# A change to a kernel

A Trainium2 kernel in raw Bass. Each change is traced through the code before it is run; then its result is given, and at the end why.

## The inputs

From the reference program:

~~~python
kernel_name = 'mk_adaln_d2_jaxref_r8_0af8b9'
~~~

The reference program's inputs, by name, type and shape:

~~~text
L0_attn_x: float32 [4, 1024, 128]
L0_attn_qkv_w: float32 [128, 384]
L0_attn_qkv_b: float32 [384]
L0_attn_out_w: float32 [128, 128]
L0_attn_out_b: float32 [128]
L0_attn_proj: float32 [16, 8, 64]
L0_ffn_Wr: float32 [128, 64]
L0_ffn_br: float32 [64]
L0_ffn_Wup: float32 [64, 128, 32]
L0_ffn_bup: float32 [64, 32]
L0_ffn_Wgate: float32 [64, 128, 32]
L0_ffn_bgate: float32 [64, 32]
L0_ffn_Wdown: float32 [64, 32, 128]
L0_ffn_bdown: float32 [64, 128]
L0_c: float32 [4, 128]
L0_wmod: float32 [128, 768]
L1_attn_W_qkv: float32 [384, 128]
L1_attn_W_out: float32 [128, 128]
L1_attn_b_out: float32 [128]
L1_ffn_w_gate: float32 [352, 128]
L1_ffn_w_up: float32 [352, 128]
L1_ffn_w_down: float32 [128, 352]
L1_c: float32 [4, 128]
L1_wmod: float32 [128, 768]
~~~

## The kernel

This version passes the check below. Parts that the changes do not touch are left out, as marked.

~~~python
from contextlib import ExitStack
import concourse.bass as bass
from concourse import mybir
F32 = mybir.dt.float32
F16 = mybir.dt.float16
BF16 = mybir.dt.bfloat16
U32 = mybir.dt.uint32
ALU = mybir.AluOpType
ACT = mybir.ActivationFunctionType
AX = mybir.AxisListType
ds = bass.ds
P = 128
NB = 4
L = 1024
T = NB * L
# ... lines 16 to 19 left out
E, HH = 64, 32
GS, NG = 64, T // 64
BUDGET = NG * 16
EBLK = E * HH // P
FS = 32768.0
LN_EPS = 1e-5
FIRST = 1
I_FF = 352
# ... lines 28 to 30 left out
    def __init__(self, eng, sem, turn=None, per=0, first=0):
        self.eng, self.sem, self.turn, self.per, self.n, self.first = eng, sem, turn, per, 0, first
# ... lines 33 to 50 left out
    step(nc.vector.tensor_reduce(mx, blocks(src), AX.X, ALU.max, apply_absolute_value=True))
# ... lines 52 to 54 left out
    return nc.vector.scalar_tensor_tensor(blocks(w["xn"][:, 0:n]), blocks(src), 1.0 - 2.0 ** -24,
                                          by_block(w["rc"][:, 0:n // 16]), ALU.mult, ALU.mult)
# ... lines 57 to 61 left out
    xn, m = w["xn"][:, 0:n], w["m"][:, 0:n]
# ... lines 63 to 67 left out
    xn = w["xn"][:, 0:n]
# ... lines 69 to 75 left out
def program(nc, x, qkv_w, qkv_b, out_w, out_b, proj, Wr, br, Wup, bup, Wgate, bgate, Wdown, bdown,
            c0, wmod0, W_qkv1, W_out1, b_out1, w_gate, w_up, w_down, c1, wmod1, out):
    hidden = nc.dram_tensor("hidden", (P, T // ST, EBLK // 2 * 3, ST), F32, kind="Internal").ap()
# ... lines 79 to 81 left out
    with ctx:
        def sb(name, shape, dt=F32):
            return ctx.enter_context(nc.sbuf_tensor(name, shape, dt))
        def scoped(stage):
# ... lines 86 to 98 left out
            def sem(name):
                taken.append(stage.enter_context(nc.semaphore(name)))
                return taken[-1]
            stage.callback(clear)
            return sem, stand
        banks = ctx.enter_context(nc.psum_tensor("bank", [P, 8, ST], F32))
        bank = [banks[:, i, :] for i in range(8)]
        XT = sb("XT", [P, T])
        Hhi, Hlo = sb("Hhi", [P, T], F16), sb("Hlo", [P, T], F16)
        ident = sb("ident", [P, P])
# ... lines 109 to 141 left out
        with ExitStack() as tmp:
            sem, stand = scoped(tmp)
            def tb(name, shape, dt=F32):
                return tmp.enter_context(nc.sbuf_tensor("prep_" + name, shape, dt))
# ... lines 146 to 150 left out
            sq = [tb(f"sq{i}", [P, ST]) for i in range(2)]
            rs, hf = ([tb(f"{n}{i}", [P, ST]) for i in range(4)] for n in ("rs", "hf"))
# ... lines 153 to 166 left out
            with nc.allow_non_contiguous_dma("small transposed weights"), nc.Block() as block:
                @block.sync
                def _(sp):
                    def load(which, dst, src):
                        sp.dma_start(dst, src).then_inc(s_[which], 16)
                        n_load[which] += 16
# ... lines 173 to 293 left out
                        nc.vector.tensor_tensor(xn[u][:], cen[u % 3], rs[u % 4][:], ALU.mult).then_inc(s_["xn"], 1)
# ... lines 295 to 335 left out
        SORTED_RUN = L // 2
# ... lines 337 to 346 left out
        def compare_exchange(dst, src, size, flip):
# ... lines 348 to 350 left out
            first, second = a[:, :, 0:m], a[:, :, m:size]
# ... lines 352 to 356 left out
        def sort_local(dve, a, stepped, base, pads, scores_in, first, last):
            held = HELD if a == 2 else None
            own = slice(a * SORTED_RUN, (a + 1) * SORTED_RUN)
# ... lines 360 to 367 left out
        class Router:
            def __init__(self, tag, tmp, sem):
                def tb(name, shape):
                    return tmp.enter_context(nc.sbuf_tensor(f"{tag}_{name}", shape, F32))
# ... lines 372 to 429 left out
                nc.vector.tensor_tensor(self.xn[:], self.xn[:], self.rs[:], ALU.mult).then_inc(self.s["xn"], 1)
# ... lines 431 to 433 left out
            def h_low(self, dve, s, u):
                own = slice(s * ST, (s + 1) * ST)
                dve.wait_ge(*self.done(u, "hi"))
                dve.wait_ge(*self.done(u, "h"))
                nc.vector.tensor_tensor(Hlo[:, own], self.hf[:], Hhi[:, own], ALU.subtract).then_inc(self.s["lo"], 1)
# ... lines 439 to 461 left out
        def causal_attention():
            NCH, NU = T // P, T // ST
            with ExitStack() as tmp:
                sem, stand = scoped(tmp)
                def tb(name, shape):
                    return tmp.enter_context(nc.sbuf_tensor("att_" + name, shape, F32))
# ... lines 468 to 478 left out
                pads = [sorting[:, i * SORTED_RUN:(i + 1) * SORTED_RUN] for i in range(2)]
# ... lines 480 to 493 left out
                rt = Router("att_rt", tmp, sem)
# ... lines 495 to 498 left out
                SORTS = {}
                for a, counts in enumerate(([6, 6, 6, 6, 6, 5, 5, 5], [8, 8, 8, 7, 7, 7], [7, 6, 6, 6])):
                    first = 0
# ... lines 502 to 505 left out
                MERGES = {26: (0, 5), 27: (5, 5)}
                stand(dma=list(s_load.values()))
                with nc.allow_non_contiguous_dma("small transposed weights"), nc.Block() as block:
                    @block.sync
                    def _(sp):
                        def load(which, dst, src):
                            sp.dma_start(dst, src).then_inc(s_load[which], 16)
                            n_load[which] += 16
# ... lines 514 to 545 left out
                    def _(pe):
# ... lines 547 to 656 left out
                        def chunk(t):
# ... lines 658 to 673 left out
                            if ph == 3:
                                if s + 1 < NU:
                                    pe.wait_ge(s_["vd"], FIRST + s + 2)
                                if s > 0:
                                    pe.wait_ge(*rt.logits_taken(s - 1))
# ... lines 679 to 804 left out
                    def _(dve):
                        def values(s):
# ... lines 807 to 811 left out
                            nc.vector.scalar_tensor_tensor(
                                v1[:, s % 2, :, :, 0:HD], psM.rearrange("p (c h e) -> p c h e", h=NH, e=HD), 1.0 / WS,
                                bv[:].rearrange("p (h e) -> p h e", e=HD).unsqueeze(1).to_broadcast([P, 4, NH, HD]),
                                ALU.mult, ALU.add).then_inc(s_["vd"], 1)
# ... lines 816 to 831 left out
                        def divide(t):
# ... lines 833 to 835 left out
                            nc.vector.tensor_scalar(den[:], res[:, :, HD], 1e-6, None, ALU.add).then_inc(s_["den"], 1)
# ... lines 837 to 842 left out
                        def add_x(s):
                            cols = slice(s * ST, (s + 1) * ST)
                            dve.wait_ge(s_["yd"], FIRST + s + 1)
                            nc.vector.tensor_tensor(XT[:, cols], XT[:, cols], yt[:], ALU.add).then_inc(s_["xu"], 1)
                        def sort(t, part):
                            if t in SORTS:
                                a, first, n = SORTS[t]
# ... lines 850 to 852 left out
                            if t in MERGES:
                                first, n = MERGES[t]
# ... lines 855 to 910 left out
                        def chunk(t):
# ... lines 912 to 932 left out
                            if ph == 2:
# ... lines 934 to 937 left out
                                if s > 0:
                                    rt.less_maximum(dve, psM, s - 1)
                            if ph == 3 and s > 0:
                                rt.take_scores(dve, psX[0], s - 1, s - 1)
                            weights(t)
                        values(0)
                        for t in range(NCH):
# ... lines 945 to 955 stand in the diff
            psC, psV = bank[7], bank[6]
            s_W, s_hh, s_dn = ([sem(f"ex_{n}{j}") for j in range(4)] for n in ("W", "hh", "dn"))
            s_pg = [[sem(f"ex_pg{i}{part}") for part in "ab"] for i in range(2)]
            s_pp = sem("ex_pp")
            s_D, s_dd, s_rec, s_y, s_x = (sem("ex_" + n) for n in ("D", "dd", "rec", "y", "x"))
            s_cen, s_sq, s_var, s_ln, s_rs, s_xn, s_h, s_hi, s_lo = (
                sem("ex_" + n) for n in ("cen", "sq", "var", "ln", "rs", "xn", "h", "hi", "lo"))
            def upto(eng, s, n):
                if not isinstance(n, int) or n > 0:
                    eng.wait_ge(s, FIRST + n)
            def tiles(eng, tile):
                tile(0, 0, 0, None)
                route_done(eng, 1)
                with eng.Fori(0, NB - 1) as r:
# ... lines 970 to 993 stand in the diff
                        for part in range(2):
                            pool.wait_ge(s_pg[j % 2][part], 16 + 16 * (t * 2 + j // 2 + 1))
                            u, g = (pg[j % 2][:, 3 * part + i, :] for i in (1, 2))
                            nc.gpsimd.tensor_tensor(u, u, g, ALU.mult).then_inc(s_pp, 1)
            def on_pe(pe):
# ... lines 999 to 1003 left out
                def variance(t):
                    upto(pe, s_sq, t + 1)
                    nc.tensor.matmul(psV[:, :], mean_w[:], sq[:], start=True, stop=True).then_inc(s_var, 1)
                def tile(t, j, b, before):
# ... lines 1008 to 1010 left out
                    for k in range(EBLK + AHEAD):
# ... lines 1012 to 1024 left out
                        if k >= AHEAD:
                            n = k - AHEAD
                            upto(pe, s_hh[n % 4], t * 4 + n // 4 + 1)
                            nc.tensor.matmul(psY[j][:, :], Wd[:, n, :], hh[n % 4][:], start=False,
                                             stop=n == EBLK - 1).then_inc(s_dn[n % 4], 1)
# ... lines 1030 to 1039 left out
            def on_act(act):
                def normal(t, b):
                    upto(act, s_cen, t + 1)
                    nc.scalar.activation(sq[:], psC[:, :], ACT.Square).then_inc(s_sq, 1)
                    upto(act, s_var, t + 1)
                    nc.scalar.activation(rs[:], psV[:, :], ACT.Ln, bias=eps_ln[:]).then_inc(s_ln, 1)
                    upto(act, s_ln, t + 1)
                    nc.scalar.activation(rs[:], rs[:], ACT.Exp, scale=-0.5).then_inc(s_rs, 1)
                    upto(act, s_xn, t + 1)
                    act.nop(nofuse=True)
                    nc.scalar.activation(Hhi[:, ds(t * ST, ST)], xn[:], ACT.Identity,
                                         bias=mod[:, 1, 0, ds(b, 1)],
                                         scale=mod[:, 1, 1, ds(b, 1)]).then_inc(s_hi, 1)
# ... lines 1053 to 1058 left out
            def on_dve(dve):
                def normalise(t, b):
                    upto(dve, s_rs, t + 1)
                    upto(dve, s_hi, t)
                    nc.vector.tensor_tensor(xn[:], psC[:, :], rs[:], ALU.mult).then_inc(s_xn, 1)
                    upto(dve, s_xn, t + 1)
                    upto(dve, s_lo, t)
                    nc.vector.tensor_scalar(hf[:], xn[:], mod[:, 1, 1, ds(b, 1)], mod[:, 1, 0, ds(b, 1)],
                                            ALU.mult, ALU.add).then_inc(s_h, 1)
                def h_low(t):
                    own = ds(t * ST, ST)
                    upto(dve, s_hi, t + 1)
                    upto(dve, s_h, t + 1)
                    nc.vector.tensor_tensor(Hlo[:, own], hf[:], Hhi[:, own], ALU.subtract).then_inc(s_lo, 1)
                def tile(t, j, b, before):
                    cols = ds(t * ST, ST)
                    for k in range(EBLK):
                        four, i = k // 4, k % 4
                        if i in (0, 2):
                            dve.wait_ge(s_pg[four % 2][i // 2], 16 + 16 * (t * 2 + four // 2 + 1))
# ... lines 1079 to 1088 left out
                        if k in (2, 4, 6, 8):
                            part = slice((k // 2 - 1) * P, k // 2 * P)
                            upto(dve, s_dd, t + 1)
                            nc.vector.reciprocal(rec[1][:, part], rec[0][:, part]).then_inc(s_rec, 1)
# ... lines 1093 to 1096 left out
                        if before is None:
                            beside(dve, k)
                    upto(dve, s_rec, t * 4 + 4)
                    upto(dve, s_dn[3], t * 4 + 4)
                    nc.vector.tensor_tensor(y[:], psY[j][:, :], rec[1][:], ALU.mult).then_inc(s_y, 1)
                    upto(dve, s_y, t + 1)
                    nc.vector.scalar_tensor_tensor(XT[:, cols], y[:], mod[:, 0, 5, ds(b, 1)],
                                                   XT[:, cols], ALU.mult, ALU.add).then_inc(s_x, 1)
# ... lines 1105 to 1111 stand in the diff
            ROUNDS = len(SHIFTS)
            AT_LOCAL, AT_HALF, AT_SWAP = 32, 45, 72
            BY_DVE = AT_SWAP + 10
            IN_ROUNDS, AHEAD = 14, 12
            NU_, NGT, NM, NOFF = 9, 6, 4, 4
            put_off = lambda m: m % 2 == 1
            puts = lambda m: m // 2
            kept = lambda m: m - m // 2
            copies = lambda m: puts(min(m, BY_DVE)) + max(m - BY_DVE, 0)
            slot = lambda m: m % EBLK // 2 * 3 + m % 2
            W = T // 2
            with ExitStack() as tmp:
                sem, stand = scoped(tmp)
                def tb(name, shape, dt=F32):
                    return tmp.enter_context(nc.sbuf_tensor("so_" + name, shape, dt))
                other = tb("other", [P, W])
                gmin = tb("gmin", [P, 32])
                kk, th = tb("kk", [P, 16]), tb("th", [P, 16])
                bits = tb("bits", [P, 8, 16], U32)
                cmp_, cnt = tb("cmp", [P, 16, 32], BF16), tb("cnt", [P, 16], F16)
                ok = tb("ok", [P, 16])
                key = [keys, tb("key1", [P, W])]
# ... lines 1134 to 1140 stand in the diff
                cg, cg16, need = tb("cg", [P, 1]), tb("cg16", [P, 1], F16), tb("need", [P, 1])
                ends, nd = tb("ends", [P, 16], F16), tb("nd", [P, 16])
                below = tb("below", [P, P], F16)
                same_half = tb("same_half", [P, P], F16)
                first_half = tb("first_half", [P, P], F16)
                same_e = tb("same_e", [P, P], F16)
                swap = tb("swap", [P, P], F16)
                ug = tb("ug", [P, NU_ + NGT, ST])
                u, g = [ug[:, i, :] for i in range(NU_)], [ug[:, NU_ + i, :] for i in range(NGT)]
                off = [tb(f"off{i}", [P, 2, ST]) for i in range(NOFF)]
                made = [tb(f"made{i}", [P, ST]) for i in range(NM)]
                psU, psG = bank[1:4], bank[4:7]
                s_U, s_G, s_u, s_g, s_made = (sem(f"so_{n}") for n in ("U", "G", "u", "g", "made"))
                s_store = [sem(f"so_store{i}") for i in range(NM)]
                s_off = [sem(f"so_off{i}") for i in range(NOFF)]
                fhi, flo = tb("fhi", [P, W], F16), tb("flo", [P, W], F16)
# ... lines 1157 to 1164 stand in the diff
                pads = [tb(f"pad{i}", [P, SORTED_RUN]) for i in range(2)]
                s_sort, s_held = sem("so_sort"), sem("so_held")
                def gate_taken(eng, m):
                    if m >= BY_DVE or m >= 0 and put_off(m):
                        eng.wait_ge(s_g, FIRST + copies(m + 1))
                    elif m >= 0:
                        eng.wait_ge(s_made, FIRST + kept(m + 1))
                PIECES = ((0, ST), (ST, W))
                s_P, s_F = sem("so_P"), sem("so_F")
                def choose(dve, i):
                    first, end = PIECES[i]
                    chunks = slice(first // P, end // P)
                    nc.vector.tensor_tensor(other[:, first:end].rearrange("p (c t) -> p c t", t=P),
                                            key[0][:, first:end].rearrange("p (c t) -> p c t", t=P),
                                            nd[:, chunks].unsqueeze(2).to_broadcast([P, (end - first) // P, P]),
                                            ALU.is_le).then_inc(s_le, 1)
                def scores(dve, i):
                    cols = slice(*PIECES[i])
                    dve.wait_ge(s_le, FIRST + i + 1)
                    nc.vector.tensor_tensor(other[:, cols], other[:, cols], from_v[:, cols], ALU.mult).then_inc(s_fd, 1)
                def low_parts(dve, i):
                    cols = slice(*PIECES[i])
                    dve.wait_ge(s_f, FIRST + i + 1)
                    nc.vector.scalar_tensor_tensor(flo[:, cols], other[:, cols], FS, fhi[:, cols], ALU.mult,
                                                   ALU.subtract).then_inc(s_fl, 1)
                def high_parts(act, i):
                    cols = slice(*PIECES[i])
                    act.wait_ge(s_fd, FIRST + i + 1)
                    nc.scalar.activation(fhi[:, cols], other[:, cols], ACT.Identity, scale=FS).then_inc(s_f, 1)
                def to_experts(pe, n):
                    i = 0 if n < 2 else 1
                    pe.wait_ge(s_f, FIRST + i + 1)
                    pe.wait_ge(s_fl, FIRST + i + 1)
# ... lines 1198 to 1208 left out
                def taken(act, n):
                    act.wait_ge(s_P, FIRST + n + 1)
                    nc.scalar.copy(F2[:, n * ST:(n + 1) * ST], bank[6 + n % 2]).then_inc(s_F, 1)
                def beside(eng, k):
                    if eng is nc.vector:
# ... lines 1214 to 1217 left out
                        if k == 7:
                            low_parts(eng, 1)
                    elif k >= EBLK - 4:
                        to_experts(eng, k - EBLK + 6)
                def route_done(eng, what):
                    if eng is nc.sync:
                        for i in range(NM):
# ... lines 1225 to 1234 stand in the diff
                            eng.wait_ge(s_g, FIRST + copies(ITEMS))
                            to_experts(eng, 0)
                            to_experts(eng, 1)
# ... lines 1238 to 1245 stand in the diff
                    @block.gpsimd
                    def _(pool):
                        step = Chain(pool, s_pc, first=FIRST)
                        for m in (below, same_half, first_half, same_e, swap, zero32):
                            step(nc.gpsimd.memset(m[:], 0.0))
                        step(nc.gpsimd.iota(kk[:], pattern=[[1, 16]], base=0, channel_multiplier=0,
# ... lines 1252 to 1254 left out
                        for h, o in ((a, z), (z, a)):
                            step(nc.gpsimd.memset(same_half[h, h], 1.0))
                            step(nc.gpsimd.memset(below[h, h], 1.0))
                            step(nc.gpsimd.affine_select(out=below[h, h], in_=below[h, h], compare_op=ALU.is_gt,
                                                         fill=0.0, base=0, pattern=[[1, E]], channel_multiplier=-1))
                            step(nc.gpsimd.memset(swap[h, o], 1.0))
                            step(nc.gpsimd.affine_select(out=swap[h, o], in_=swap[h, o], compare_op=ALU.is_equal,
                                                         fill=0.0, base=0, pattern=[[-1, E]], channel_multiplier=1))
                            step(nc.gpsimd.memset(same_e[h, :], 1.0))
                            step(nc.gpsimd.affine_select(out=same_e[h, :], in_=same_e[h, :], compare_op=ALU.is_equal,
# ... lines 1265 to 1271 stand in the diff
                            i = kept(m)
                            pool.wait_ge(s_g, FIRST + copies(m + 1))
                            pool.wait_ge(s_store[i % NM], 16 + 16 * (i // NM))
                            nc.gpsimd.tensor_tensor(made[i % NM][:], u[i % NU_][:], g[(i - kept(BY_DVE)) % NGT][:],
                                                    ALU.mult).then_inc(s_made, 1)
                        ex_pool(pool)
                    @block.scalar
                    def _(act):
# ... lines 1280 to 1283 left out
                        for m in range(ITEMS):
                            k, n = m % EBLK, m - BY_DVE
                            act.wait_ge(s_U, FIRST + m + 1)
                            if put_off(m):
                                i = puts(m)
                                act.wait_ge(s_off[i % NOFF], 16 + 16 * (i // NOFF))
                                to_u, to_g = off[i % NOFF][:, 0, :], off[i % NOFF][:, 1, :]
                            else:
                                i = kept(m)
                                if i >= NU_:
                                    act.wait_ge(s_made, FIRST + i - NU_ + 1)
                                to_u, to_g = u[i % NU_], g[(i - kept(BY_DVE)) % NGT]
                            nc.scalar.activation(to_u, psU[m % 3][:, :], ACT.Silu, bias=bu[:, k:k + 1],
                                                 scale=1.0 / WS).then_inc(s_u, 1)
                            if n >= 0 or put_off(m):
                                act.wait_ge(s_G, FIRST + m + 1)
                                act.wait_ge(s_u, FIRST + m + 1)
                                if not put_off(m) and kept(m) - kept(BY_DVE) >= NGT:
# ... lines 1302 to 1311 stand in the diff
                        high_parts(act, 1)
                        for n in range(2, T // ST):
                            taken(act, n)
                        ex_act(act)
                    @block.sync
                    def _(sp):
                        def store(first, last):
                            for m in range(first, last):
                                tile = hidden[:, m // EBLK, :, :]
                                if put_off(m):
                                    i = puts(m)
                                    sp.wait_ge(s_g, FIRST + copies(m + 1))
                                    sp.dma_start(tile[:, slot(m):slot(m) + 2, :], off[i % NOFF][:]).then_inc(
                                        s_off[i % NOFF], 16)
                                else:
# ... lines 1327 to 1336 stand in the diff
                    def _(pe):
                        rt.centre(pe, bank[0], LAST, 0)
                        rt.variance(pe, bank[7], 0)
                        def up_and_gate(first, last):
                            for m in range(first, last):
                                tile, k = m // EBLK, m % EBLK
                                cols, w = slice(tile * ST, tile * ST + ST), slice(k * P, k * P + P)
                                if m > 2:
                                    pe.wait_ge(s_u, FIRST + m - 2)
                                split_mm(nc, psU[m % 3][:, :], Wu[0][:, w], Wu[1][:, w], Hhi[:, cols],
                                         Hlo[:, cols]).then_inc(s_U, 1)
                                gate_taken(pe, m - 3)
                                split_mm(nc, psG[m % 3][:, :], Wg[0][:, w], Wg[1][:, w], Hhi[:, cols],
                                         Hlo[:, cols]).then_inc(s_G, 1)
# ... lines 1351 to 1353 left out
                        at = BY_DVE + AHEAD
                        up_and_gate(2, at)
                        pe.wait_ge(s_pc, FIRST + N_MASKS)
                        pe.wait_ge(*rt.done(0, "td"))
                        for r in range(ROUNDS):
                            pe.wait_ge(s_cnt, FIRST + r + 1)
# ... lines 1360 to 1363 left out
                            at += n
                        pe.wait_ge(s_eq, FIRST + 1)
                        nc.tensor.matmul(bank[0][:, 0:32], ones16[:], gt[:], start=True, stop=True)
                        nc.tensor.matmul(bank[0][:, 32:64], first_half[:], eq[:], start=True, stop=True)
                        nc.tensor.matmul(bank[0][:, 64:96], below[:], eq[:], start=True, stop=True)
                        nc.tensor.matmul(bank[0][:, 96:128], same_half[:], eq[:], start=True, stop=True).then_inc(s_pe, 1)
# ... lines 1370 to 1379 stand in the diff
                        ex_pe(pe)
                    @block.vector
                    def _(dve):
                        def rest(first, last):
                            sort_local(dve, 2, s_held, FIRST - HELD, pads, (), first, last)
                        n = HELD
# ... lines 1386 to 1394 left out
                        def products(n):
                            nonlocal made_n
                            for m in range(made_n, made_n + n):
# ... lines 1398 to 1402 left out
                                dve.wait_ge(s_store[i % NM], 16 + 16 * (i // NM))
                                nc.vector.scalar_tensor_tensor(made[i % NM][:], psG[m % 3][:, :], bg[:, k:k + 1],
                                                               u[i % NU_][:], ALU.add, ALU.mult).then_inc(s_made, 1)
# ... lines 1406 to 1415 left out
                        cur, at = key[0], 0
                        def exchange(size, flip, cols=slice(0, W)):
                            nonlocal cur, at
                            at = 1 - at
# ... lines 1420 to 1434 left out
                        nc.vector.tensor_tensor(key[0][0:E, :], key[1][0:E, :], other[0:E, ::-1], ALU.max)
                        step(nc.vector.tensor_tensor(key[0][E:P, :], key[1][E:P, :], other[E:P, ::-1], ALU.min))
                        cur, at = key[0], 0
                        m = W
                        while m > GS:
# ... lines 1440 to 1446 stand in the diff
                        for r in range(ROUNDS):
                            step(nc.vector.tensor_tensor(th[:].bitcast(U32), lo.bitcast(U32).to_broadcast([P, 16]),
                                                         bits[:, r, :], ALU.bitwise_or))
                            step(nc.vector.tensor_tensor(cmp_[:], G.unsqueeze(1).to_broadcast([P, 16, 32]),
                                                         th[:].unsqueeze(2).to_broadcast([P, 16, 32]), ALU.is_ge))
                            nc.vector.tensor_reduce(cnt[:], cmp_[:], AX.X, ALU.add).then_inc(s_cnt, 1)
# ... lines 1453 to 1460 left out
                        step(nc.vector.tensor_reduce(h01[:], bank[0][:, 0:64], AX.X, ALU.add))
                        step(nc.vector.tensor_tensor_scan(cum[:], bank[0][:, 96:128], zero32[:], 0.0, ALU.add, ALU.add))
                        step(nc.vector.tensor_tensor(cum[:], cum[:], bank[0][:, 96:128], ALU.subtract))
                        step(nc.vector.scalar_tensor_tensor(pre, bank[0][:, 64:96], h01[:], cum[:], ALU.add, ALU.add))
                        step(nc.vector.scalar_tensor_tensor(pre, pre, float(BUDGET), eq[:], ALU.is_lt, ALU.mult))
# ... lines 1466 to 1486 stand in the diff
                        nc.vector.tensor_scalar(nd[E:P, :], bank[0][E:P, 176:192], -1.0, need[E:P, :], ALU.mult, ALU.add)
                        nc.vector.tensor_scalar(nd[0:E, 1:16], bank[0][0:E, 176:191], -1.0, need[0:E, :], ALU.mult, ALU.add)
                        step(nc.vector.tensor_scalar(nd[0:E, 0:1], need[0:E, :], 1.0, None, ALU.mult))
                        step(nc.vector.tensor_scalar(nd[:], nd[:], 0.0, None, ALU.max))
                        choose(dve, 0)
# ... lines 1492 to 1495 left out
        def linear_attention(H32):
            EPS = 1e-6
            NT, CH = T // ST, ST // P
            with ExitStack() as tmp:
                sem, stand = scoped(tmp)
                def tb(name, shape):
                    return tmp.enter_context(nc.sbuf_tensor("la_" + name, shape, F32))
# ... lines 1503 to 1507 left out
                at, ot = ([tb(f"{n}{j}", [P, ST]) for j in range(2)] for n in ("at", "ot"))
                sq, rs, xn = (tb(n, [P, ST]) for n in ("sq", "rs", "xn"))
                names = ("one", "kv", "k", "v", "acc", "q", "qd", "kvd", "kT", "kTd", "M", "Md", "nd", "dn", "rd", "at",
                         "t", "ot", "x", "cen", "sq", "var", "ln", "rs", "xn", "h")
                s_ = {n: sem("la_" + n) for n in names}
                psKV, psQ, psA, psN, psS, psT, psC = bank[0:2], bank[2], bank[3], bank[4], bank[5], bank[6], bank[7]
                def upto(eng, name, n):
                    if n > 0:
                        eng.wait_ge(s_[name], FIRST + n)
# ... lines 1517 to 1520 left out
                with nc.Block() as block:
# ... lines 1522 to 1526 left out
                    def _(pe):
# ... lines 1528 to 1548 left out
                        def turned(b):
                            upto(pe, "kvd", b + 1)
                            upto(pe, "dn", 2 * b)
                            nc.tensor.transpose(psS[:, 0:P], kv[b % 2][:, 0:P], ident[:]).then_inc(s_["kT"], 1)
# ... lines 1553 to 1577 left out
                        def variance(t):
# ... lines 1579 to 1581 left out
                            nc.tensor.matmul(psQ, mean_w[:], sq[:], start=True, stop=True).then_inc(s_["var"], 1)
# ... lines 1583 to 1620 left out
                    def _(act):
# ... lines 1622 to 1635 left out
                        def square(t):
                            upto(act, "cen", t + 1)
                            upto(act, "var", t)
                            nc.scalar.activation(sq[:], psC, ACT.Square).then_inc(s_["sq"], 1)
                        def inverse_root(t):
                            upto(act, "var", t + 1)
                            upto(act, "xn", t)
                            nc.scalar.activation(rs[:], psQ, ACT.Ln, bias=eps_ln[:]).then_inc(s_["ln"], 1)
                            upto(act, "ln", t + 1)
                            nc.scalar.activation(rs[:], rs[:], ACT.Exp, scale=-0.5).then_inc(s_["rs"], 1)
# ... lines 1646 to 1678 left out
                    def _(dve):
                        def keys(g):
                            upto(dve, "v", g + 1)
                            upto(dve, "acc", g - 3)
                            nc.vector.tensor_scalar(kt[g % 4][:], psKV[g % 2].rearrange(
                                "p (i a e) -> p i a e", i=2, a=2)[:, :, 0, :], 0.0, WS * EPS, ALU.max,
                                ALU.add).then_inc(s_["k"], 1)
                        def queries(t):
                            upto(dve, "q", t + 1)
                            nc.vector.tensor_scalar(qT[:, t * ST:(t + 1) * ST], psQ, 0.0, WS * EPS, ALU.max,
                                                    ALU.add).then_inc(s_["qd"], 1)
# ... lines 1690 to 1698 left out
                        def divide(t):
# ... lines 1700 to 1706 left out
                            nc.vector.tensor_tensor(at[t % 2][:].rearrange("p (c e) -> p c e", e=P),
                                                    psN.rearrange("p (c e) -> p c e", e=P),
                                                    rd[:].unsqueeze(2).to_broadcast([P, CH, P]),
                                                    ALU.mult).then_inc(s_["at"], 1)
                        def add_x(t):
                            own = slice(t * ST, (t + 1) * ST)
                            upto(dve, "ot", t + 1)
                            nc.vector.tensor_tensor(XT[:, own], XT[:, own], ot[t % 2][:], ALU.add).then_inc(s_["x"], 1)
                        def normalise(t):
                            upto(dve, "rs", t + 1)
                            upto(dve, "h", t)
                            nc.vector.tensor_tensor(xn[:], psC, rs[:], ALU.mult).then_inc(s_["xn"], 1)
# ... lines 1719 to 1744 left out
        def fp4_network():
            CH = ST // P
            NT = T // ST
            with ExitStack() as tmp:
                sem, stand = scoped(tmp)
                def tb(name, shape, dt=F32):
                    return tmp.enter_context(nc.sbuf_tensor("ff_" + name, shape, dt))
# ... lines 1752 to 1777 left out
                with nc.Block() as block:
                    @block.tensor
                    def _(pe):
# ... lines 1781 to 1798 left out
                        def hidden_back(t, k, ps):
# ... lines 1800 to 1803 left out
                            for c in range(CH):
                                at = c * I_FF + k * P
# ... lines 1806 to 1969 left out
                            nc.gpsimd.tensor_tensor(w["xn"][:], w["xn"][:], w["m"][:], ALU.subtract).then_inc(s_grid, 1)
                            pool.wait_ge(s_grid, FIRST + t + 1)
                            upto(pool, s_T3, t * 3)
                            nc.gpsimd.tensor_tensor(blocks(hq[:]), blocks(w["xn"][:]), by_block(w["sc"][:]),
                                                    ALU.mult).then_inc(s_hq, 1)
# ... lines 1975 to 2007 left out
~~~

## The check

Each version is built for the chip and then run in the instruction-level simulator with its race detector on. The run must end, and the outputs must be finite and agree with the reference within bounds. A version can fail by a data race, a semaphore race, a deadlock, NaN or inf, wrong values, a read of memory that it has not written, or a refusal by the build. The simulator fills memory that was never written with NaN and refuses most reads of bytes that still belong to an earlier tile.

## Change 1, to the kernel above

~~~diff
--- before.py
+++ after.py
@@ -945,11 +945,11 @@
                             chunk(t)
                         divide(NCH - 1)
                         add_x(NU - 1)
-        def experts(sem, ug, spare, route_done, beside):
+        def experts(sem, ug, at, spare, route_done, beside):
             NT, AHEAD, NJ = T // ST, 2, EBLK // 4
-            pg = [ug[:, 6 * i:6 * i + 6, :] for i in range(2)]
+            pg = [ug[:, at[i]:at[i] + 6, :] for i in range(2)]
             parts = (slice(0, 3), slice(3, 6))
-            rec, y = [ug[:, 12, :], ug[:, 13, :]], ug[:, 14, :]
+            rec, y = [ug[:, at[2], :], ug[:, at[3], :]], ug[:, at[4], :]
             hh = spare[4:8]
             sq, rs, xn, hf = spare[0:4]
             psW, psY, psD = bank[0:4], bank[4:6], bank[6]
@@ -970,24 +970,24 @@
                     tile(r * 2 + 1, 1, r, r)
                     tile(r * 2 + 2, 0, r + 1, r)
                 tile(NT - 1, 1, NB - 1, NB - 1)
+            def load(sp, t, j, part):
+                own = parts[part]
+                sp.dma_start(pg[j % 2][:, own, :], hidden[:, ds(t, 1), 6 * j + own.start:6 * j + own.stop, :].rearrange(
+                    "p t k c -> p (t k) c")).then_inc(s_pg[j % 2][part], 16)
             def on_sp(sp):
-                def load(t, j, part):
-                    own = parts[part]
-                    sp.dma_start(pg[j % 2][:, own, :], hidden[:, ds(t, 1), 6 * j + own.start:6 * j + own.stop, :].rearrange(
-                        "p t k c -> p (t k) c")).then_inc(s_pg[j % 2][part], 16)
                 def buffer_used(t, j, part):
                     for i in (2 * part, 2 * part + 1):
                         sp.wait_ge(s_hh[i], FIRST + t * 4 + j + 1)
-                route_done(sp, load)
+                route_done(sp, 0)
                 with sp.Fori(0, NT - 1) as t:
                     for j in range(NJ):
                         for part in range(2):
                             buffer_used(t, j, part)
-                            load(t + (j + 2) // NJ, (j + 2) % NJ, part)
+                            load(sp, t + (j + 2) // NJ, (j + 2) % NJ, part)
                 for j in range(NJ - 2):
                     for part in range(2):
                         buffer_used(NT - 1, j, part)
-                        load(NT - 1, j + 2, part)
+                        load(sp, NT - 1, j + 2, part)
             def on_pool(pool):
                 for t in range(NT):
                     for j in range(NJ):
@@ -1105,7 +1105,7 @@
                 tiles(dve, tile)
                 normalise(NT - 1, NB - 1)
                 h_low(NT - 1)
-            return on_sp, on_pe, on_act, on_dve, on_pool, s_pg[0] + s_pg[1]
+            return on_sp, on_pe, on_act, on_dve, on_pool, load, s_pg[0] + s_pg[1]
         def route():
             ITEMS = T // ST * EBLK
             SHIFTS = (27, 23, 19, 15, 11, 7, 3, 0)
@@ -1134,7 +1134,8 @@
                 gt, eq, sel = tb("gt", [P, 32], F16), tb("eq", [P, 32], F16), tb("sel", [P, 32], F16)
                 h01, ne, lo_s, cum = tb("h01", [P, 1]), tb("ne", [P, 1]), tb("lo", [P, 1]), tb("cum", [P, 32])
                 zero32 = tb("zero32", [P, 32])
-                vv, v = tb("vv", [P, 2]), tb("v", [P, 1])
+                vh, v_1, vr, v = tb("vh", [P, 1]), tb("v_1", [1, E]), tb("vr", [1, P]), tb("v", [P, 1])
+                v_row, v_col = bank[7][0:1, 192:192 + P], bank[7][:, 192 + P:193 + P]
                 from_v = tb("from_v", [P, W])
                 scr = bank[7]
                 G, lo, pre, gm, chosen = (scr[:, 32 * i:32 * i + n] for i, n in enumerate((32, 1, 32, 32, 32)))
@@ -1157,8 +1158,8 @@
                 s_pc, s_dve, s_top = sem("so_pc"), sem("so_dve"), sem("so_top")
                 s_sw, s_cnt, s_tot = sem("so_sw"), sem("so_cnt"), sem("so_tot")
                 s_eq, s_pe, s_sel, s_ne = (sem("so_" + n) for n in ("eq", "pe", "sel", "ne"))
-                s_fl, s_fd, s_vh, s_vo, s_cg, s_cgt, s_ends, s_ofs, s_f, s_le = (
-                    sem("so_" + n) for n in ("fl", "fd", "vh", "vo", "cg", "cgt", "ends", "ofs", "f", "le"))
+                s_fl, s_fd, s_vh, s_vo, s_cg, s_cgt, s_ends, s_ofs, s_f, s_le, s_sorted, s_vr = (
+                    sem("so_" + n) for n in ("fl", "fd", "vh", "vo", "cg", "cgt", "ends", "ofs", "f", "le", "sorted", "vr"))
                 N_MASKS = 22
                 last, LAST = NB - 1, T // ST - 1
                 rt = Router("so_rt", tmp, sem)
@@ -1225,10 +1226,6 @@
                             eng.wait_ge(s_store[i], 16 + 16 * (kept(ITEMS) // NM))
                         for i in range(NOFF):
                             eng.wait_ge(s_off[i], 16 + 16 * (puts(ITEMS) // NOFF))
-                        what(0, 0, 0)
-                        what(0, 0, 1)
-                        what(0, 1, 0)
-                        what(0, 1, 1)
                     elif eng is nc.tensor:
                         if what == 0:
                             eng.wait_ge(s_u, FIRST + ITEMS)
@@ -1238,8 +1235,19 @@
                         eng.wait_ge(s_F, FIRST + (1 if what == 0 else T // ST))
                     elif eng is nc.vector and what == 0:
                         eng.wait_ge(s_made, FIRST + kept(ITEMS))
-                ex_sp, ex_pe, ex_act, ex_dve, ex_pool, s_pg = experts(
-                    sem, ug, [t[:] for t in (rt.sq, rt.rs, rt.xn, pads[0], *made)],
+                        for i in range(NM):
+                            eng.wait_ge(s_store[i], 16 + 16 * (kept(ITEMS) // NM))
+                AT = (1, 7, 13, 14, 0)
+                def first_loads(sp, i):
+                    for j in range(2):
+                        for part in range(2):
+                            slots = range(AT[j] + 3 * part, AT[j] + 3 * part + 3)
+                            if i == max(max(n for n in range(kept(ITEMS)) if n % NU_ == k) if k < NU_ else
+                                        max(n for n in range(kept(BY_DVE), kept(ITEMS))
+                                            if (n - kept(BY_DVE)) % NGT == k - NU_) for k in slots):
+                                ex_load(sp, 0, j, part)
+                ex_sp, ex_pe, ex_act, ex_dve, ex_pool, ex_load, s_pg = experts(
+                    sem, ug, AT, [t[:] for t in (rt.sq, rt.rs, rt.xn, pads[0], *made)],
                     route_done, beside)
                 stand(dma=s_store + s_off + s_pg)
                 with nc.allow_low_precision("counts up to 2048, exact in float16"), nc.Block() as block:
@@ -1265,7 +1273,7 @@
                                                          fill=0.0, base=0, pattern=[[0, 2], [-1, E]],
                                                          channel_multiplier=1))
                         assert step.n == N_MASKS
-                        pool.wait_ge(s_cnt, FIRST + 1)
+                        pool.wait_ge(s_sorted, FIRST + 1)
                         for m in range(BY_DVE, ITEMS):
                             if put_off(m):
                                 continue
@@ -1302,10 +1310,6 @@
                                     act.wait_ge(s_made, FIRST + kept(m) - NGT + 1)
                                 nc.scalar.activation(to_g, psG[m % 3][:, :], ACT.Identity,
                                                      bias=bg[:, k:k + 1]).then_inc(s_g, 1)
-                            if n == AHEAD + IN_ROUNDS - 1:
-                                act.wait_ge(s_vh, FIRST + 1)
-                                act.dma_start(vv[0:E, 1:2], vv[E:P, 0:1]).then_inc(s_vo, 16)
-                                act.dma_start(vv[E:P, 1:2], vv[0:E, 0:1]).then_inc(s_vo, 16)
                         high_parts(act, 0)
                         for n in range(2):
                             taken(act, n)
@@ -1327,10 +1331,16 @@
                                     i = kept(m)
                                     sp.wait_ge(s_made, FIRST + i + 1)
                                     sp.dma_start(tile[:, slot(m), :], made[i % NM][:]).then_inc(s_store[i % NM], 16)
+                                    if first > 0:
+                                        first_loads(sp, i)
                         store(0, AT_SWAP)
                         sp.wait_ge(s_top, FIRST + 1)
                         sp.dma_start(other[0:E, :], key[1][E:P, :]).then_inc(s_sw, 16)
                         sp.dma_start(other[E:P, :], key[1][0:E, :]).then_inc(s_sw, 16)
+                        for i in range(NM):
+                            sp.wait_ge(s_store[i], 16 + 16 * ((kept(EBLK) - i + NM - 1) // NM))
+                        for i in range(NOFF):
+                            sp.wait_ge(s_off[i], 16 + 16 * ((puts(EBLK) - i + NOFF - 1) // NOFF))
                         store(AT_SWAP, ITEMS)
                         ex_sp(sp)
                     @block.tensor
@@ -1370,10 +1380,15 @@
                         up_and_gate(at, at + 1)
                         pe.wait_ge(s_sel, FIRST + 1)
                         nc.tensor.matmul(bank[0][:, 128:160], same_e[:], sel[:], start=True, stop=True).then_inc(s_ne, 1)
-                        up_and_gate(at + 1, at + 7)
+                        pe.wait_ge(s_vh, FIRST + 1)
+                        nc.tensor.transpose(v_row, vh[:], ident[:]).then_inc(s_vo, 1)
+                        up_and_gate(at + 1, at + 2)
+                        pe.wait_ge(s_vr, FIRST + 2)
+                        nc.tensor.transpose(v_col, vr[0:1, :], ident[0:1, 0:1]).then_inc(s_vo, 1)
+                        up_and_gate(at + 2, at + 5)
                         pe.wait_ge(s_cg, FIRST + 1)
                         nc.tensor.matmul(bank[0][:, 160:161], same_e[:], cg16[:], start=True, stop=True).then_inc(s_cgt, 1)
-                        up_and_gate(at + 7, at + 9)
+                        up_and_gate(at + 5, at + 9)
                         pe.wait_ge(s_ends, FIRST + 1)
                         nc.tensor.matmul(bank[0][:, 176:192], swap[:], ends[:], start=True, stop=True).then_inc(s_ofs, 1)
                         up_and_gate(at + 9, ITEMS)
@@ -1440,7 +1455,8 @@
                             exchange(m, False)
                             m //= 2
                         groups = cur[:].rearrange("p (g k) -> p g k", k=GS)
-                        step(nc.vector.memset(lo, 0.0))
+                        nc.vector.memset(lo, 0.0).then_inc(s_sorted, 1)
+                        dve.wait_ge(s_sorted, FIRST + 1)
                         step(nc.vector.tensor_reduce(G, groups, AX.X, ALU.add))
                         step(nc.vector.tensor_reduce(gmin[:], groups, AX.X, ALU.min))
                         dve.wait_ge(s_pc, FIRST + N_MASKS)
@@ -1466,21 +1482,27 @@
                         nc.vector.tensor_tensor(sel[:], pre, gt[:], ALU.add).then_inc(s_sel, 1)
                         step(nc.vector.tensor_tensor(chosen, pre, gt[:], ALU.add))
                         step(nc.vector.scalar_tensor_tensor(gm, chosen, 0.0, gmin[:], ALU.is_equal, ALU.max))
-                        nc.vector.tensor_reduce(vv[:, 0:1], gm, AX.X, ALU.min).then_inc(s_vh, 1)
+                        nc.vector.tensor_reduce(vh[:], gm, AX.X, ALU.min).then_inc(s_vh, 1)
                         dve.wait_ge(s_ne, FIRST + 1)
                         step(nc.vector.tensor_reduce(ne[:], bank[0][:, 128:160], AX.X, ALU.add))
-                        dve.wait_ge(s_vh, FIRST + 1)
-                        dve.wait_ge(s_vo, FIRST + 32)
-                        step(nc.vector.tensor_reduce(v[:], vv[:], AX.X, ALU.min))
+                        dve.wait_ge(s_vo, FIRST + 1)
+                        nc.vector.tensor_copy(v_1[0:1, :], v_row[:, 0:E]).then_inc(s_vr, 1)
+                        dve.wait_ge(s_vr, FIRST + 1)
+                        nc.vector.tensor_tensor(vr[0:1, :].rearrange("p (h e) -> p h e", e=E),
+                                                v_1[0:1, :].unsqueeze(1).to_broadcast([1, 2, E]),
+                                                v_row[:, E:P].unsqueeze(1).to_broadcast([1, 2, E]),
+                                                ALU.min).then_inc(s_vr, 1)
+                        dve.wait_ge(s_vo, FIRST + 2)
+                        step(nc.vector.tensor_copy(v[:], v_col))
                         step(nc.vector.tensor_scalar(key[0][:], RS[:], v[:], None, ALU.is_gt, ALU.add, accum_out=cg[:]))
                         nc.vector.tensor_reduce(cg16[:], cg[:], AX.X, ALU.max).then_inc(s_cg, 1)
                         step(nc.vector.tensor_scalar(key[1][:], RS[:], v[:], None, ALU.is_equal))
+                        step(nc.vector.tensor_tensor_scan(other[:], key[1][:], key[1][:], 0.0, ALU.add, ALU.max))
+                        run = other[:].rearrange("p (c t) -> p c t", t=P)
+                        nc.vector.tensor_reduce(ends[:], run[:, :, P - 1:P], AX.X, ALU.max).then_inc(s_ends, 1)
                         dve.wait_ge(s_cgt, FIRST + 1)
                         step(nc.vector.scalar_tensor_tensor(need[:], ne[:], float(GS), bank[0][:, 160:161], ALU.mult,
                                                             ALU.subtract))
-                        step(nc.vector.tensor_tensor_scan(other[:], key[1][:], key[1][:], 0.0, ALU.add, ALU.max))
-                        run = other[:].rearrange("p (c t) -> p c t", t=P)
-                        nc.vector.tensor_reduce(ends[:], run[:, :, P - 1:P], AX.X, ALU.max).then_inc(s_ends, 1)
                         step(nc.vector.tensor_tensor(key[0][:], other[:], key[1][:], ALU.mult))
                         nc.vector.scalar_tensor_tensor(from_v[:], RS[:], v[:], RS[:], ALU.is_ge, ALU.mult)
                         dve.wait_ge(s_ofs, FIRST + 1)
~~~

### Trace

1. The diff, hunk by hunk.
- `experts` takes `at`; `pg`, `rec` and `y` move inside `ug`.
- `load` leaves `on_sp`, takes `sp`, and is returned.
- `vv` goes; `vh`, `v_1`, `vr` and the PSUM views `v_row`, `v_col` in bank 7 arrive.
- Semaphores `s_sorted` and `s_vr` are new; `s_vo` now counts compute increments.
- `route_done` on sync loses four loads; on vector it gains `s_store` waits.
- `AT` and `first_loads` are new.
- Pool waits on `s_sorted` instead of `s_cnt`.
- The two ACT DMAs of `vv` go.
- Sync calls `first_loads` in the second `store`, behind new `s_store`/`s_off` waits.
- PE gains two transposes and new item splits.
- DVE signals `s_sorted`, combines `v` through bank 7, and moves the scan and `ends` ahead of `need`.

2. Layout of `ug`. EBLK = 64*32/128 = 16. T/ST = 8 (ST = 512 fits bank tiles [P, 8, ST]), so ITEMS = 128, kept(128) = 64, BY_DVE = 82, kept(82) = 41. `ug` has 9+6 = 15 slots. `pg[0]` takes 1-6, `pg[1]` takes 7-12, `rec` takes 13 and 14, `y` takes 0. They are disjoint and in bounds.

3. Do the first loads overwrite live products? Last users by kept index:
- u slots 1 to 8: 55 to 62; slot 0: 63.
- g slots 9 to 14, from (n-41)%6: 59, 60, 61, 62, 63, 58.
- Part (0,0), slots 1-3: i = 57. Part (0,1), slots 4-6: i = 60. Part (1,0), slots 7-9: i = 62. Part (1,1), slots 10-12: i = 62.

Each is issued after `sp.wait_ge(s_made, FIRST + i + 1)`, so the last reader has completed. A later ACT write to those slots would need a later index, and none exists. All four fall in `store(72, 128)`, each once.

4. Is tile 0 of `hidden` in DRAM by then? kept(16) = puts(16) = 8. For i = 0 the wait is 16+16*(11//4) = 48, for i = 3 16+16*(8//4) = 48, and the same for `s_off`. Could increments of two DMAs mix? Before `made[i % NM]` is rewritten its writer waits for 16+16*(i//NM), and ACT does likewise for `off`, so one store per semaphore is in flight. Value 48 therefore means two complete stores. The Trainium skill's DMA page asks for one semaphore per in-flight slot, and this is kept.

5. The removed loads once implied that all stores were done before DVE wrote `hh`, which is `made`. The early loads lose that implication. The new vector lines `eng.wait_ge(s_store[i], 16 + 16 * (kept(ITEMS) // NM))` restore it: 272 = 16+16*16. The call of `route_done` with 0 on vector stands in left-out lines, as does the writer of `rec[0]`, and neither is guessed at. Sync still waits for every store before its loop loads later tiles.

6. Pool's new wait. The old `s_cnt` + 1 kept DVE's `s_made` increments ahead of pool's. Between `memset(lo)` and the first `cnt` reduction the lines are all printed: G, gmin, the `s_pc` wait, th, cmp. No product lies there, so the same DVE products precede `s_sorted`. `dve.wait_ge(s_sorted, FIRST + 1)` also covers `lo` before the next step. Closed.

7. New transposes: operands. `vh` [128,1] with `ident` [128,128] gives [1,128] at columns 192-319. `vr[0:1,:]` with `ident[0:1,0:1]` gives [128,1] at column 320. Both are F32 and inside the 512 columns of bank 7; `scr` uses 0-159. `vh` is wholly written by the reduction, and `vr` by a [1,2,64] output. The min takes one SBUF and one PSUM input, which is legal. A transpose writes its input uncast, so equality with `v` survives. The value is min(vh[e], vh[64+e]) in both halves, as before.

8. Bank 7 ordering. PE waits `s_vh`, after DVE's last `gm` read. DVE then reads only bank 0 until `s_vo` + 1. The copy makes `s_vr` + 1 and the min makes + 2. PE waits for + 2, then writes `v_col`, and DVE waits `s_vo` + 2. Every bank 7 pair is ordered. `psU` and `psG` use banks 1-6.

9. Can the waits deadlock? PE order is ne, transpose, item at+1, second transpose, items at+2..at+4, cgt, items at+5..at+8, ofs, rest. DVE order is sel, vh, ne read, v_1, vr, v, cg, ends, cgt wait, need, ofs wait. Each wait has its increment earlier in the other chain. The splits 1, 2, 5, 9 are contiguous, so no item is lost.

10. Bank 0 after the move. PE writes column 160 (cgt) after `s_cg`. DVE meanwhile works in SBUF: `key[1]`, the scan and `ends`. So that write is free of DVE.

Next, DVE does `reduce(ends).then_inc(s_ends, 1)`, then `wait_ge(s_cgt, FIRST + 1)`, then reads `bank[0][:, 160:161]` for `need`. PE does `wait_ge(s_ends, FIRST + 1)` and writes `bank[0][:, 176:192]`. What orders the `need` read against that write? In the old order the `need` step finished before the scan and before `s_ends`, so PE's write came after it. Now `s_ends` is raised before the read.

11. Could `up_and_gate(at + 5, at + 9)` supply the order? It waits on `s_u` (ACT) and `gate_taken`. With m-3 at or above BY_DVE that means `s_g` from ACT. ACT waits on `s_made`, which pool makes here. None depends on DVE's `need`. The four items only take time: eight split products usually outlast DVE's short read, but no semaphore enforces it. If DVE is late, PE writes bank 0 in all quadrants while DVE reads it.

The columns differ (160 against 176-191), yet the Trainium skill's PSUM page says collisions go by bank and quadrant, and that a synchronising wait must guard by bank. The suspicion stands.

12. Remaining places. `nd` reads columns 176-191 after `s_ofs`. `other` is rewritten by the scan behind earlier `step` waits that cover its readers, and `need` is read only after its step. SBUF grows by under 1 KiB per partition; the total cannot be formed from the printed lines.

13. Weighing. Loads, stores, `v` exchange and pool start close with their waits. The one fault is the unordered pair in bank 0: DVE's read of column 160 and PE's `swap` matmul, opened by raising `s_ends` before the `need` read. A detector that orders by bank should report it. One that looks only at bytes or actual overlap may let it through, since the columns differ and timing is kind. The forecast is a data race through a PSUM bank conflict.

Verdict before the run: it fails with a data race (chance of passing: 36 in 100).

### Result

The version failed with a data race.

~~~text
PsumBankConflict: PSUM bank conflict (core 0): PE WRITE(bank) and the earlier DVE READ(bank) both use PSUM bank 0, partitions 0-31, and nothing orders them: the earlier instruction is DVE instruction #911 and engine PE is only synchronized with DVE instructions through #910.
Prior Instruction I-10060 : DVE TensorScalarPtr wait:S[so_cgt]>=2 out=[dt.float32@so_need_set:[[1, 128], [1, 1]]] in=[dt.float32@so_ne_set:[[1, 128], [1, 1]], 64, dt.float32@bank_set+160:[[4096, 128], [1, 1]]] op0=AluOpType.mult reverse0=False op1=AluOpType.subtract reverse1=False apply_transpose=False is_tensor_scalar_addr=False is_scalar_tensor_tensor=True is_tensor_tensor_scan=False negate_second_output=False  update:S[so_dve]++1
Current Instruction I-8941 :  PE Matmult wait:S[so_ends]>=2 out=[dt.float32@bank_set+176:[[4096, 128], [1, 16]]] in=[dt.float16@so_ends_set:[[16, 128], [1, 16]], dt.float16@so_swap_set:[[128, 128], [1, 128]]] start_tensor_calc=True stop_tensor_calc=True tile_size=(128, 128) tile_position=(0, 0)  update:S[so_ofs]++1
~~~

## Trying a fix

Steps 10 and 11 found this fault. DVE #911 is the `need` read of `bank_set+160` behind `so_cgt`; the PE write at `bank_set+176` waits only for `so_ends`, which covers DVE through #910. The repair must raise `s_ends` after `need` completes; the scan can stay early.

~~~diff
--- before.py
+++ after.py
@@ -1499,9 +1499,9 @@
                         step(nc.vector.tensor_scalar(key[1][:], RS[:], v[:], None, ALU.is_equal))
                         step(nc.vector.tensor_tensor_scan(other[:], key[1][:], key[1][:], 0.0, ALU.add, ALU.max))
-                        run = other[:].rearrange("p (c t) -> p c t", t=P)
-                        nc.vector.tensor_reduce(ends[:], run[:, :, P - 1:P], AX.X, ALU.max).then_inc(s_ends, 1)
                         dve.wait_ge(s_cgt, FIRST + 1)
                         step(nc.vector.scalar_tensor_tensor(need[:], ne[:], float(GS), bank[0][:, 160:161], ALU.mult,
                                                             ALU.subtract))
+                        run = other[:].rearrange("p (c t) -> p c t", t=P)
+                        nc.vector.tensor_reduce(ends[:], run[:, :, P - 1:P], AX.X, ALU.max).then_inc(s_ends, 1)
                         step(nc.vector.tensor_tensor(key[0][:], other[:], key[1][:], ALU.mult))
                         nc.vector.scalar_tensor_tensor(from_v[:], RS[:], v[:], RS[:], ALU.is_ge, ALU.mult)
~~~

The `need` step completes before the `ends` reduction raises `s_ends`, so the `swap` matmul follows the bank 0 read. No deadlock arises: PE raises `s_cgt` before it waits for `s_ends`, and its items between need nothing from this part of DVE. Counts and space are unchanged. The remaining risk is a fault behind this one, in the early loads or in left-out lines; the printed waits there close, so passing is likelier. Chance of passing: 86 in 100.

The patched version passed the check.

The run confirms that `s_ends` raised after the `need` step orders the pair; the patched version was not run on a chip. The patch cures the fault. It gives up the `ends` reduction ahead of the `s_cgt` wait, while the scan stays early. A separate semaphore raised by `need`, with a PE wait on it before the `swap` matmul, would mend it too, so the "must" before the patch was too strict: `s_ends` itself need not be raised after `need`. The early loads were not tested alone.

## Why change 1 failed

The rule comes from the Trainium skill's PSUM page: two engines must be kept apart by bank and quadrant, whatever the columns. Before the change `need` stood in a `step(...)` ahead of the scan and of `s_ends`, and that protected the read.

On a chip an overlap of a TensorE write with a VectorE read raises `PSUM_COLLISION` and spoils the read. How often the two would meet is not run.

The trace in hindsight. The forecast was right, and by the right cause. Step 10 decided it by asking what orders the `need` read against the write at `176:192`; step 11 ruled out the intervening products. Recounted: the last users 57, 60, 62 and 62, the store values 48 and 272, and the item splits 1, 2, 5 and 9 all hold. The result settles the doubt in step 13 whether different columns would let the pair through: the message names bank 0, partitions 0-31, although the columns differ. Step 5 left the `rec[0]` writer and the vector call of `route_done` open on left-out lines. The patched version keeps the early loads, the transposes and the `s_sorted` wait, and it passed the check. No second fault was named.

To carry over. When an instruction that raises a semaphore is moved ahead of a PSUM access on the same engine, check every PSUM access by another engine that the semaphore releases against that access by bank and quadrant, not by column.
